# A change to a kernel

A Trainium2 kernel in raw Bass. Each change is traced through the code before it is run; then its result is given, and at the end why.

## The inputs

From the reference program:

~~~python
kernel_name = 'mk_decoder_postln_d1_seqx_r8_f8d048'
~~~

The reference program's inputs, by name, type and shape:

~~~text
x: float32 [32, 56, 128]
ctx_1024: float32 [32, 1500, 128]
L0_attn_Wq: float32 [128, 128]
L0_attn_Wk: float32 [128, 128]
L0_attn_Wv: float32 [128, 128]
L0_attn_Wo: float32 [128, 128]
L0_attn_Ww1: float32 [128, 8]
L0_attn_Ww2: float32 [8, 128]
L0_attn_Wb: float32 [128, 16]
L0_attn_Wf: float32 [128, 16]
L0_attn_delta: float32 [16]
L0_xattn_Wq: float32 [128, 128]
L0_xattn_bq: float32 [128]
L0_xattn_Wk: float32 [128, 128]
L0_xattn_bk: float32 [128]
L0_xattn_Wv: float32 [128, 128]
L0_xattn_bv: float32 [128]
L0_ffn_ln1_g: float32 [128]
L0_ffn_ln1_b: float32 [128]
L0_ffn_w_qkv: float32 [128, 384]
L0_ffn_b_qkv: float32 [384]
L0_ffn_w_o: float32 [128, 128]
L0_ffn_b_o: float32 [128]
L0_ffn_ln2_g: float32 [128]
L0_ffn_ln2_b: float32 [128]
L0_ffn_gate_w: float32 [128, 8]
L0_ffn_gate_b: float32 [8]
L0_ffn_W1: float32 [8, 128, 512]
L0_ffn_b1: float32 [8, 512]
L0_ffn_W2: float32 [8, 512, 128]
L0_ffn_b2: float32 [8, 128]
~~~

## The kernel

This version passes the check below. Parts that the changes do not touch are left out, as marked.

~~~python
from contextlib import ExitStack
import concourse.bass as bass
from concourse import mybir
F32 = mybir.dt.float32
F32R = mybir.dt.float32r
I32 = mybir.dt.int32
ALU = mybir.AluOpType
ACT = mybir.ActivationFunctionType
AX = mybir.AxisListType
NB, NS, D, H = 32, 56, 128, 16
HD = D // H
NT = NB // 2
TP = 2 * NS
NTOK = NB * NS
CH = 4
CW = NTOK // CH
# ... lines 17 to 20 left out
NCTX = 1500
NCC = 12
CR = NCTX // NCC
CE = 112
SLOTS = 5
QP = 120
# ... lines 27 to 41 left out
JT = CR % JL
# ... lines 43 to 45 left out
SCALE_D = float(D) ** -0.5
# ... lines 47 to 89 left out
    return 4 if live(i - 1, NT) else 0
def out_bank(n):
    return (5, 6, 7)[n] if n < 3 else 5 + (n + 1) % 2
def build(nc, a, out):
    ctx = ExitStack()
    with ctx:
        def sb(name, shape, dtype=F32):
            return ctx.enter_context(nc.sbuf_tensor(name, shape, dtype))
        def sem(name):
            return ctx.enter_context(nc.semaphore(name))
        ps = ctx.enter_context(nc.psum_tensor("ps", [128, 8, 512], F32))
        ident = sb("ident", [128, 128])
        blockones = sb("blockones", [128, 128])
        head_win = sb("head_win", [128, 28 + 128])
        fc_win = sb("fc_win", [128, 28 + 128])
        fc_neg = sb("fc_neg", [128, T8 * H])
# ... lines 106 to 111 stand in the diff
        wbf = sb("wbf", [D, 2 * H]); wb_rep = sb("wb_rep", [D, D]); wf_rep = sb("wf_rep", [D, D]); both_ones = wb_rep[0:TP, 0:6 * HD]
        delta = sb("delta", [D, 1])
        eps_ww = sb("eps_ww", [128, 1]); eps_ln = sb("eps_ln", [128, 1]); minus_half = sb("minus_half", [128, 1])
        xw = sb("xw", [D, 2, D])
        xwqk = sb("xwqk", [D, D]); xwvT = sb("xwvT", [D, D])
        wqkv = sb("wqkv", [D, 3 * D]); w_o = sb("w_o", [D, D]); gate_w = sb("gate_w", [D, NE])
        cols = sb("cols", [D, 9])
        BQ, BK, G1, B1, FQ, FK, FV, G2, B2 = (cols[:, i:i + 1] for i in range(9))
        rows = sb("rows", [1, 2 * D + NE])
        rows_b = sb("rows_b", [TP, 2 * D + NE])
        BVR, BOR, GBR = rows_b[:, 0:D], rows_b[:, D:2 * D], rows_b[:, 2 * D:]
        b1_nat = sb("b1_nat", [NE * FC, 128]); prep = sb("prep", [128, NE * FC + 3]); b1T = prep[:, 0:NE * FC]; b1e = sb("b1e", [128, 2, FC])
        b2_nat = sb("b2_nat", [NE, D])
        BQK, BKQ, BQB = (prep[:, NE * FC + i:NE * FC + i + 1] for i in range(3))
        w1r = sb("w1r", [D, 2, FF]); w2r = sb("w2r", [128, 2, FC, D])
        with nc.sbuf_tensor("early", [128, 2 * NTOK], F32) as early:
            pass
        xh = sb("xh", [D, NTOK], F32R); xl = sb("xl", [D, NTOK], F32R)
        with nc.sbuf_tensor("xT", [D, 4 * FF], F32) as xT:
            pass
        w1h = sb("w1h", [D, 2, FF], F32R); w1l = sb("w1l", [D, 2, FF], F32R)
        res = sb("res", [TP, NT, D])
        v_nat = sb("v_nat", [128, NT, D])
        acc = v_nat[0:TP]
        x2n = sb("x2n", [TP, NT, D])
        small = sb("small", [128, 4, 80])
        stage = sb("stage", [128, 4, 3, D]); xwk = stage[:, 0, 0, :]
        lg = sb("lg", [TP, NT, NE]); ew = sb("ew", [TP, NT, NE]); gt = sb("gt", [TP, 6, NT, NE])
        gs = sb("gs", [TP, 6, NT]); iota8 = sb("iota8", [TP, NE])
# ... lines 141 to 152 left out
        R1 = Region("R1", 7 * NTOK + 2 * NTOK)
        rest1 = sb("rest1", [128, R1.size])
        R2 = Region("R2", NK * NB * NS)
        hid = sb("hid", [128, 2, FC, CW]); rest2 = sb("rest2", [128, R2.size - 2 * FC * CW])
        qT, kT, wT, bwT, fcT, tmpA, tmpB = (R1.take(NTOK) for _ in range(7))
        halves = R1.at
        T_of = {"E": R1.take(HB * (NK - 2) * T8), "Q": R1.take(HB * (NK - 1) * T8), "F": early[:, 2 * HB * NS:2 * HB * NS + 784]}
        X_of = {"E": R1.take(HB * (NK - 2) * T8), "Q": R1.take(HB * (NK - 1) * T8), "F": early[:, 2 * HB * NS + 784:2 * HB * NS + 1568]}
        ve0 = R1.take(HB * (NK - 2) * T8)
        Tq = early[:, 0:2 * HB * NS].rearrange("p (r n) -> p r n", r=2)
        R1.restart(5 * NTOK)
        qxp = R1.take(HB * (NK - 1) * XQ).rearrange("p (b c t x) -> p b c t x", c=NK - 1, t=T8, x=4)
        E = R2.take(NK * NB * NS).rearrange("p (k n) -> p k n", k=NK)
        R1.restart(halves)
        pa = R1.take(2 * NK * 128).rearrange("p (r n) -> p r n", r=2)
        paT = R1.take(2 * NK * 128).rearrange("p (r n) -> p r n", r=2)
        vpa = early[:, 0:2 * 640].rearrange("p (r n) -> p r n", r=2)
        R1.restart(); R2.restart()
        ctxr = R1.take(SLOTS * 2 * NCC * D).rearrange("p (r b n) -> p r b n", r=SLOTS, b=2)
        ctx_end = R1.at
# ... lines 173 to 179 stand in the diff
        R1.restart(2 * NCC * D)
        hs = R1.take(4 * 2 * TP).rearrange("p (r b n) -> p r b n", r=4, b=2)
        qs = R1.take(2 * TP).rearrange("p (r n) -> p r n", r=2)
        km = R1.take(2 * 4 * TP).rearrange("p (r f n) -> p r f n", r=2, f=4)
        pf_at = R1.at
        pf = R1.take(2 * H * NS).rearrange("p (r n) -> p r n", r=2)
        pfT = R1.take(2 * 8 * QP).rearrange("p (r n) -> p r n", r=2)
        vpf = R1.take(4 * 2 * 384).rearrange("p (r b n) -> p r b n", r=4, b=2)
        ofT = R1.take(2 * TP).rearrange("p (r n) -> p r n", r=2)
        h2s = R1.take(4 * TP).rearrange("p (r n) -> p r n", r=4)
        ri = R1.take(2 * TP).rearrange("p (r n) -> p r n", r=2)
        xm = R1.take(2 * TP).rearrange("p (r n) -> p r n", r=2)
        w1m = R1.take(2 * FF).rearrange("p (r n) -> p r n", r=2)
        accT = R1.take(NTOK)
        R1.restart()
        wtd = R1.take(CW)
        R1.restart(pf_at)
        ewB = R1.take(2 * NTOK).rearrange("p (r n) -> p r n", r=2)
        vq = [qx[:, h * HB * (NK - 1) * T8:(h + 1) * HB * (NK - 1) * T8].rearrange("p (b c t) -> p b c t", c=NK - 1, t=T8) for h in range(2)]
# ... lines 199 to 202 left out
        fct8 = sb("fct8", [128, NB, NK])
        rowmax = sb("rowmax", [128, NB]); rowsum = sb("rowsum", [128, NK, NB]); rinv = sb("rinv", [128, NK, NB])
        qball = rowmax[0:QP, 0:NT]
        s_const = sem("s_const"); s_link = sem("s_link")
        s_x = sem("s_x"); s_w1 = sem("s_w1")
        s_rep = sem("s_rep")
        s_pe0 = sem("s_pe0"); s_ev0 = sem("s_ev0"); s_wk = sem("s_wk"); s_sq = sem("s_sq"); s_act0 = sem("s_act0"); s_dve0 = sem("s_dve0")
        s_T = sem("s_T"); s_U = sem("s_U"); s_X = sem("s_X"); s_K = sem("s_K"); s_Tq = sem("s_Tq"); s_S = sem("s_S")
        s_shift = sem("s_shift"); s_max = sem("s_max"); s_sub = sem("s_sub"); s_exp = sem("s_exp")
        s_sum = sem("s_sum"); s_rinv = sem("s_rinv"); s_mask = sem("s_mask"); s_ve = sem("s_ve"); s_vq = sem("s_vq")
        s_qx = sem("s_qx"); s_qb = sem("s_qb"); s_ex = sem("s_ex"); s_far = sem("s_far"); s_fe = sem("s_fe"); s_ne = sem("s_ne"); s_nf = sem("s_nf")
        s_first = sem("s_first")
        s_out = sem("s_out"); s_w2 = sem("s_w2"); s_prep = sem("s_prep"); s_prep_ev = sem("s_prep_ev")
        a_zero = sem("a_zero"); a_ps = sem("a_ps"); a_tr = sem("a_tr"); a_pt = sem("a_pt"); a_vp = sem("a_vp")
        a_pv = sem("a_pv"); a_o = sem("a_o"); a_wo = sem("a_wo"); a_y = sem("a_y"); a_st = sem("a_st"); a_mv = sem("a_mv")
        a_ln = sem("a_ln"); a_rs = sem("a_rs"); a_x1 = sem("a_x1"); a_xt = sem("a_xt"); a_xe = sem("a_xe"); a_rb = sem("a_rb")
        b_ctx = [sem(f"b_ctx{u}") for u in range(SLOTS)]
# ... lines 220 to 226 stand in the diff
        c_sc = sem("c_sc"); c_mx = sem("c_mx"); c_sub = sem("c_sub"); c_exp = sem("c_exp"); c_ri = sem("c_ri")
        c_ptr = sem("c_ptr"); c_pte = sem("c_pte"); c_pv = sem("c_pv"); c_o = sem("c_o"); c_wo = sem("c_wo")
        c_y = sem("c_y"); c_st = sem("c_st"); c_mv = sem("c_mv"); c_ln = sem("c_ln"); c_rs = sem("c_rs"); c_h = sem("c_h")
        c_ht = sem("c_ht"); c_hte = sem("c_hte"); c_xm = sem("c_xm"); c_xh = sem("c_xh"); c_xl = sem("c_xl"); c_gt = sem("c_gt"); c_lg = sem("c_lg"); c_acc = sem("c_acc")
        m_link = sem("m_link"); m_e = sem("m_e"); m_ew = sem("m_ew"); m_ewt = sem("m_ewt"); m_ewe = sem("m_ewe"); m_b2 = sem("m_b2"); m_ewk = sem("m_ewk"); m_ewb = [sem(f"m_ewb{u}") for u in range(2)]
        m_b1 = sem("m_b1"); m_acc0 = sem("m_acc0"); m_w = [sem(f"m_w{u}") for u in range(2)]; m_wo = [sem(f"m_wo{u}") for u in range(2)]; m_hid = sem("m_hid"); m_relu = sem("m_relu")
        m_out = sem("m_out"); m_acc = sem("m_acc"); m_wm = sem("m_wm"); m_wh = sem("m_wh"); m_wl = sem("m_wl");m_wt = sem("m_wt"); f_tr = sem("f_tr"); f_add = sem("f_add")
        f_st = sem("f_st"); f_mv = sem("f_mv"); f_ln = sem("f_ln"); f_rs = sem("f_rs")
        f_y = sem("f_y")
        qkeep = nc.dram_tensor("qkeep", (JL, 4, NTOK), F32, kind="Internal").ap()
        ewk = nc.dram_tensor("ewk", (NE, NTOK), F32, kind="Internal").ap()
        xflat = a["x"].rearrange("b n d -> (b n) d").rearrange("(i p) d -> p i d", p=TP)
        def tok(t):
            return t[:, 0:NTOK].rearrange("p (b n) -> p b n", n=NS)
        def groups(t, half):
# ... lines 242 to 256 left out
        def _(sp):
            sp.dma_start(res[:, :, :], xflat).then_inc(s_x, 16)
# ... lines 259 to 278 left out
            def context(i, u):
                sp.dma_start(ctxr[0:CE, u], ctx_v[i][0:CE]).then_inc(b_ctx[u], 16)
                sp.dma_start(ctxr[CE:CR, u], ctx_v[i][CE:CR]).then_inc(b_ctx[u], 16)
                if i < SLOTS:
                    sp.dma_start(ctxr[CR:128, u], ctx_v[i][0:128 - CR]).then_inc(b_ctx[u], 16)
            def keep_queries(h):
                sp.wait_ge(b_qxe, NT // 2 * (h + 1))
                ts = slice(h * (NTOK // 2), (h + 1) * (NTOK // 2))
                for k in range(4):
                    sp.dma_start(qkeep[:, k, ts], qx[JL * k:JL * k + JL, ts]).then_inc(b_qk[h], 16)
# ... lines 289 to 294 left out
            for i in range(NT):
                if i == SLOTS - 1:
# ... lines 297 to 301 left out
                if i == SLOTS:
                    keep_queries(1)
                    queries(2)
                if i >= SLOTS:
                    queries(i - 2)
                    sp.wait_ge(b_pv, i - SLOTS + 1)
                context(i, i % SLOTS)
# ... lines 309 to 319 left out
            def weights_of_tokens(e):
                sp.dma_start(ewB[:, e % 2, :], ewk[e].unsqueeze(0).broadcast_to([128, NTOK])).then_inc(m_ewb[e % 2], 16)
# ... lines 322 to 324 left out
            weights_of_tokens(0)
            weights_of_tokens(1)
            for e in range(2, NE):
                sp.wait_ge(m_wl, e - 1)
                first_matrix(e)
                sp.wait_ge(m_out, CH * (e - 1))
                second_matrix(e)
                sp.wait_ge(m_acc, (e - 1) * CH)
                weights_of_tokens(e)
            oflat = out.rearrange("b n d -> (b n) d").rearrange("(i p) d -> p i d", p=TP)
            for c in range(CH):
                sp.wait_ge(f_y, 4 * (c + 1))
                sp.dma_start(oflat[:, 4 * c:4 * c + 4, :], acc[:, 4 * c:4 * c + 4, :]).then_inc(s_out, 16)
            sp.wait_ge(s_out, 16 * CH)
        NW1 = 9 * 16
        NW2 = 20 * 16
# ... lines 341 to 347 stand in the diff
            def link(ins):
                links[0] += 1
                ins.then_inc(s_link, 1)
                pool.wait_ge(s_link, links[0])
            pool.memset(eps_ww[:, :], 1e-6)
            pool.memset(eps_ln[:, :], EPS)
            pool.memset(minus_half[:, :], -0.5)
            link(pool.memset(ident[:, :], 0.0))
            pool.affine_select(out=ident[:, :], in_=ident[:, :], compare_op=ALU.not_equal, fill=1.0,
                               base=0, pattern=[[-1, 128]], channel_multiplier=1).then_inc(s_const, 1)
            bo = blockones[:, :].rearrange("p (g d) -> p g d", d=HD)
            link(pool.memset(blockones[:, :], 1.0))
            link(pool.affine_select(out=bo, in_=bo, compare_op=ALU.is_ge, fill=0.0,
                                    base=0, pattern=[[-HD, H], [0, HD]], channel_multiplier=1))
            link(pool.affine_select(out=bo, in_=bo, compare_op=ALU.is_ge, fill=0.0,
                                    base=HD - 1, pattern=[[HD, H], [0, HD]], channel_multiplier=-1))
# ... lines 364 to 372 left out
                                    base=0, pattern=[[-4 * HD, 4], [0, T8], [-HD, 4]], channel_multiplier=1))
            link(pool.memset(causal8[:, :], 0.0))
            for g in range(4):
                tile = causal8[4 * T8 * g:4 * T8 * (g + 1), :]
                link(pool.affine_select(out=tile, in_=tile, compare_op=ALU.is_ge, fill=NEG,
                                        base=0, pattern=[[-4, T8]], channel_multiplier=1))
            link(pool.memset(half_mask[:, :], 1.0))
            link(pool.affine_select(out=half_mask[:, 0:HD], in_=half_mask[:, 0:HD], compare_op=ALU.is_ge, fill=0.0,
                                    base=NS - 1, pattern=[[0, HD]], channel_multiplier=-1))
            link(pool.affine_select(out=half_mask[:, HD:], in_=half_mask[:, HD:], compare_op=ALU.is_ge, fill=0.0,
                                    base=-NS, pattern=[[0, HD]], channel_multiplier=1))
            link(pool.tensor_copy(quad_mask[:, :], blockones[:, 0:4 * HD:HD]))
            for g in range(1, 4):
                link(pool.tensor_tensor(quad_mask[:, :], quad_mask[:, :], blockones[:, 4 * HD * g:4 * HD * (g + 1):HD], ALU.add))
            link(pool.iota(iota8[:, :], pattern=[[1, NE]], base=0, channel_multiplier=0, allow_small_or_imprecise_dtypes=True))
            link(pool.memset(edge[96:97, 0:64], 1.0))
# ... lines 389 to 394 stand in the diff
            pool.memset(E[:, :, :], 0.0).then_inc(s_const, 1)
            pool.wait_ge(s_dve0, 1)
            link(pool.memset(tmpB[:, :], 1.0))
            pool.memset(tmpB[:, 0:NTOK:NS], 0.0).then_inc(s_first, 1)
            def query_products(half, t):
                n = T8 * half + t
                if t > 0:
                    pool.wait_ge(s_K, NR * half + 3 * (t - 1) + 1)
                if n >= 2:
                    pool.wait_ge(s_S, n - 1)
                o = Tq[:, n % 2, 0:HB * NK * (t + 1)].rearrange("p (g j) -> p g j", j=t + 1)
                nc.gpsimd.tensor_tensor(o, groups(kT, half)[:, :, 0:t + 1],
                                        groups(qT, half)[:, :, t:t + 1].broadcast_to([128, HB * NK, t + 1]), ALU.mult).then_inc(s_Tq, 1)
            def decays(half, c):
                W = T8 * (c + 1)
                bs = slice(half * HB, (half + 1) * HB)
# ... lines 411 to 414 left out
                nc.gpsimd.tensor_tensor(e, e, tok(fcT)[:, bs, 0:W], ALU.add).then_inc(s_nf, 1)
# ... lines 416 to 427 left out
            def rstd(var, eps_sum, out, mv, ln, rs, j):
                pool.wait_ge(mv, j + 1)
                nc.gpsimd.tensor_tensor(eps_sum, var, eps_ln[0:TP, :], ALU.add).then_inc(ln, 1)
# ... lines 431 to 440 left out
            def body_a(i, u):
                if live(i, NT):
                    if past(i, 2):
                        pool.wait_ge(a_pv, i - 1)
                    pool.tensor_copy(vpa[0:QP, u % 2, :].rearrange("p (h c) -> p h c", c=5 * HD)[:, :, 0:HD],
                                     v_nat[0:QP, bass.ds(i, 1), :].rearrange("p i (h d) -> p (i h) d", d=HD)).then_inc(a_vp, 1)
# ... lines 447 to 450 left out
                if live(j, NT):
                    rstd(stat(u - 3, MV1 + 1), stat(u - 3, LN1), stat(u - 3, RS1), a_mv, a_ln, a_rs, j)
                j = i - 4
                if live(j, NT):
                    pool.wait_ge(a_x1, j + 1)
                    nc.gpsimd.tensor_tensor(res[:, bass.ds(j, 1), :].rearrange("p i d -> p (i d)"), stage[0:TP, (u - 4) % 4, 1, :], BVR,
                                            ALU.add).then_inc(a_rb, 1)
            pipeline(pool, NT, 4, 12, 4, body_a)
            def body_b(i):
                j = i - 2
                if 0 <= j < NT:
                    x2 = stage[0:TP, j % 4, 1, :]
                    var = stat(j, MV1 + 1)
                    pool.wait_ge(b_mv, j + 1)
                    nc.gpsimd.tensor_tensor(stat(j, LN1), var, eps_ln[0:TP, :], ALU.add).then_inc(b_ln, 1)
                    nc.gpsimd.tensor_scalar(stat(j, LN2), var, 1.0 + EPS, EPS * EPS, ALU.mult, ALU.add).then_inc(b_ln, 1)
                    pool.wait_ge(b_ln, 2 * (j + 1))
                    nc.gpsimd.tensor_tensor(stat(j, RS1, 2), stat(j, LN1, 2), minus_half[0:TP, :].broadcast_to([TP, 2]),
                                            ALU.pow).then_inc(b_rs, 1)
                    pool.wait_ge(b_x2, j + 1)
                    nc.gpsimd.tensor_tensor(res[:, j, :], x2, BOR, ALU.add).then_inc(b_rb, 1)
# ... lines 472 to 480 left out
            def rstd_last(c):
                four = slice(4 * c, 4 * c + 4)
                pool.wait_ge(f_mv, 4 * (c + 1))
                nc.gpsimd.tensor_tensor(gs[:, 1, four], gt[:, 1, four, 1], eps_ln[0:TP, :].broadcast_to([TP, 4]), ALU.add).then_inc(f_ln, 1)
# ... lines 485 to 487 left out
                for i in range(4 * c, 4 * c + 4 if c < CH - 1 else 4 * c):
                    nc.gpsimd.tensor_scalar(acc[:, i, :], acc[:, i, :], gt[:, 1, i, 0:1], gs[:, 2, i:i + 1],
                                            ALU.subtract, ALU.mult).then_inc(f_y, 1)
            def body_c(i, u):
# ... lines 492 to 494 left out
                if live(i, NT):
                    pool.wait_ge(b_hte, i + 1)
# ... lines 497 to 502 left out
                if live(j, NT):
                    rstd(stat(u - 5, MV1 + 1), stat(u - 5, LN1), stat(u - 5, RS1), c_mv, c_ln, c_rs, j)
                    pool.wait_ge(c_y, j + 1)
                    pool.wait_ge(b_rb, 2 * NT)
                    nc.gpsimd.tensor_tensor(acc[:, bass.ds(j, 1), :].rearrange("p i d -> p (i d)"), stage[0:TP, (u - 5) % 4, 0, :],
                                            x2n[:, bass.ds(j, 1), :].rearrange("p i d -> p (i d)"), ALU.add).then_inc(c_acc, 1)
# ... lines 509 to 528 left out
        def _(act):
            def chunk(t, c):
                return t[:, c * CW:(c + 1) * CW]
            for c in range(CH):
                act.wait_ge(s_pe0, 1 + c)
                nc.scalar.copy(chunk(xT, c), ps[:, c, 0:CW]).then_inc(s_ev0, 1)
            for c in range(CH):
                act.wait_ge(s_pe0, 5 + c)
                nc.scalar.copy(tmpA[0:HD, c * CW:(c + 1) * CW], ps[0:HD, 4 + c, 0:CW]).then_inc(s_ev0, 1)
            for c in range(CH):
                act.wait_ge(s_pe0, 13 + c)
                nc.scalar.activation(chunk(bwT, c), ps[:, 4 + c, 0:CW], ACT.Exp, scale=-1.0).then_inc(s_ev0, 1)
# ... lines 541 to 547 left out
            nc.scalar.activation(tmpB[:, :], tmpB[:, :], ACT.Exp, scale=-0.5).then_inc(s_act0, 1)
            act.wait_ge(s_act0, 1)
            nc.scalar.activation(bwT[:, :], bwT[:, :], ACT.Exp, scale=-1.0).then_inc(s_act0, 1)
# ... lines 551 to 554 left out
            for half in range(2):
                nc.scalar.copy(vq[half], chunks(qT, half)[:, :, 1:, :]).then_inc(s_vq, 1)
            act.wait_ge(s_w1, NW1)
            for c in range(CH):
                act.wait_ge(s_pe0, 29 + c)
                nc.scalar.activation(chunk(fcT, c), ps[:, 4 + c, 0:CW], ACT.Identity, bias=delta[:, :]).then_inc(s_ev0, 1)
# ... lines 561 to 563 left out
            nc.scalar.activation(tmpA[:, :], tmpA[:, :], ACT.Exp, scale=-1.0).then_inc(s_act0, 1)
# ... lines 565 to 567 left out
            nc.scalar.copy(fct8[:, :, :], ps[:, 6, 0:NB * NK].rearrange("p (b k) -> p b k", k=NK)).then_inc(s_prep_ev, 1)
            for c in range(CH):
                act.wait_ge(s_prep, 2 + c)
                nc.scalar.copy(chunk(fcT, c), ps[:, 7 - c % 2, 0:CW]).then_inc(s_prep_ev, 1)
            act.wait_ge(s_prep, 6)
            nc.scalar.copy(xwqk[:, :], ps[:, 7, 0:D])
            nc.scalar.copy(xwvT[:, :], ps[:, 7, D:2 * D])
            nc.scalar.copy(prep[:, :], ps[:, 7, 2 * D:2 * D + NE * FC + 3]).then_inc(s_prep_ev, 1)
            act.wait_ge(s_prep, 7)
            nc.scalar.copy(rows_b[:, :], ps[0:TP, 6, 0:2 * D + NE]).then_inc(s_prep_ev, 1)
            for j in range(CH):
                act.wait_ge(s_prep, 8 + j)
                nc.scalar.copy(v_nat[0:QP, 4 * j:4 * j + 4, :].rearrange("p i d -> p (i d)"), ps[0:QP, 7 - j % 2, :]).then_inc(s_prep_ev, 1)
# ... lines 581 to 593 left out
            def near_logits(half):
# ... lines 595 to 598 left out
                for c in range(NK):
                    nc.scalar.copy(E[:, c, half * HB * NS:(half + 1) * HB * NS].rearrange("p (b j) -> p b j", j=NS)[:, :, T8 * c:T8 * (c + 1)],
                                   src[:, :, c, :]).then_inc(s_ne, 1)
            def far_out(half, u):
# ... lines 603 to 606 left out
                nc.scalar.copy(tok(to)[:, batches(half, q), 0:W],
# ... lines 608 to 633 left out
            def body_a(i, u):
                far_outs(i, 0)
                if live(i, NT):
# ... lines 637 to 639 left out
                    nc.scalar.copy(paT[0:QP, u % 2, :],
                                   ps[0:QP, probs_bank(i, u):probs_bank(i, u) + 2, :].rearrange("p b n -> p (b n)")[:, 0:NK * 128])\
# ... lines 642 to 650 left out
                if live(j, NT):
# ... lines 652 to 654 left out
                    nc.scalar.activation(qx[:, bass.ts(j, TP)], ps[:, 7, 128:128 + TP], ACT.Identity, bias=BQK).then_inc(b_qxe, 1)
                j = i - 1
                if live(j, NT):
                    act.wait_ge(a_pv, j + 1)
                    if past(j, 2):
                        act.wait_ge(a_wo, j - 1)
                    nc.scalar.copy(oTa[:, (u - 1) % 2, :].rearrange("p (b n) -> p b n", b=2), ps[:, 4:6, 0:NS]).then_inc(a_o, 1)
                far_outs(i, 2)
                j = i - 4
                if live(j, NT):
                    act.wait_ge(a_xt, j + 1)
                    nc.scalar.copy(xT[:, bass.ts(j, TP)], ps[:, 7, 0:TP]).then_inc(a_xe, 1)
            pipeline(act, NT, 5, 12, 4, body_a)
            def turned_probs(j, r):
                act.wait_ge(b_ptr, 3 * j + r + 1)
                if r == 0 and j >= 2:
                    act.wait_ge(b_pv, j - 1)
                nc.scalar.copy(pxT[0:CR, j % 2, r * 4 * QP:(r + 1) * 4 * QP], ps[0:CR, 4 + (3 * j + r) % 2, 0:4 * QP])\
                    .then_inc(b_pta, 1)
# ... lines 674 to 690 stand in the diff
                j = i - 3
                if 0 <= j < NT:
                    act.wait_ge(b_ht, j + 1)
                    nc.scalar.activation(xT[:, j * TP:(j + 1) * TP], ps[:, 6, 0:TP], ACT.Identity, bias=B1,
                                         scale=G1).then_inc(b_hte, 1)
                j = i - 1
                if 0 <= j < NT:
                    turned_probs(j, 1)
                    turned_probs(j, 2)
                if i < NT:
                    act.wait_ge(b_nb, i + 1)
                    if i >= 2:
                        act.wait_ge(b_ptr, 3 * (i - 1))
                    nc.scalar.activation(px[0:QP, i % 2].rearrange("p c (g n) -> p g c n", n=JL),
                                         ps[0:QP, 0:4, 0:SW].rearrange("p g (c n) -> p g c n", n=JL), ACT.Exp, bias=stat(i, NBI, 1, QP),
                                         scale=SCALE_D, accum_out=stat(i, DEN, 1, QP)).then_inc(b_exp, 1)
            def upper_act(e):
# ... lines 708 to 711 left out
                nc.scalar.copy(b1e[:, u, :], b1T[:, e * FC:(e + 1) * FC]).then_inc(m_b1, 1)
# ... lines 713 to 717 left out
                nc.scalar.copy(w1h[:, u, :], w1m[:, u, :]).then_inc(m_wh, 1)
# ... lines 719 to 727 left out
            def second_bias_act(c):
                act.wait_ge(m_b2, c + 1)
                nc.scalar.copy(accT[:, c * CW:(c + 1) * CW], ps[:, 0, 0:CW]).then_inc(m_acc0, 1)
            def body_c(i, u):
                if live(i, NT):
# ... lines 733 to 735 left out
                    nc.scalar.activation(qs[:, u % 2, :], ps[:, 0, 0:TP], ACT.Identity, bias=FQ).then_inc(c_q, 1)
                j = i - 5
                if live(j, NT):
# ... lines 739 to 742 left out
                    nc.scalar.activation(h2s[:, (u - 5) % 4, :], ps[:, 0, 0:TP], ACT.Identity, bias=B2,
                                         scale=G2).then_inc(c_hte, 1)
                j = i - 2
                if live(j, NT):
# ... lines 747 to 749 left out
                    nc.scalar.copy(pfT[0:TP, u % 2, :].rearrange("p (k n) -> p k n", k=2), ps[0:TP, 5:7, 0:4 * QP]).then_inc(c_pte, 1)
                j = i - 1
                if live(j, NT):
                    act.wait_ge(c_sub, j + 1)
                    p = pf[0:QP, (u - 1) % 2, :]
                    nc.scalar.activation(p, p, ACT.Exp, scale=SCALE_HD).then_inc(c_exp, 1)
                j = i - 6
                if live(j, NT):
                    act.wait_ge(c_xm, j + 1)
                    nc.scalar.copy(xh[:, bass.ts(j, TP)], xm[:, u % 2, :]).then_inc(c_xh, 1)
# ... lines 760 to 782 left out
        def _(dve):
            dve.wait_ge(s_const, 1)
            dve.tensor_reduce(rowmax[:, 0:T8], ident[:, :].rearrange("p (h d) -> p d h", d=HD), AX.X, ALU.add).then_inc(s_mask, 1)
# ... lines 786 to 792 left out
            for c in range(CH):
# ... lines 794 to 796 left out
                dve.tensor_tensor(cols_of(tmpB, c), cols_of(wT, c), cols_of(wT, c), ALU.mult).then_inc(s_sq, 1)
# ... lines 798 to 802 left out
            dve.tensor_tensor(wT[:, :], wT[:, :], tmpB[:, :], ALU.mult).then_inc(s_dve0, 1)
            dve.wait_ge(s_dve0, 1)
            def beta_w():
                dve.wait_ge(s_act0, 3)
                dve.scalar_tensor_tensor(bwT[:, :], bwT[:, :], 2.0, wT[:, :], ALU.mult, ALU.mult).then_inc(s_dve0, 1)
                dve.wait_ge(s_dve0, 2)
            def gates():
# ... lines 810 to 813 left out
                dve.tensor_tensor_scan(fcT[:, :], tmpB[:, :], tmpA[:, :], 0.0, ALU.mult, ALU.add).then_inc(s_dve0, 1)
# ... lines 815 to 820 left out
            def products(n):
# ... lines 822 to 829 left out
                dve.tensor_tensor(four_d(T_of[kind], kind, step, width_of(kind, step)), target, w.broadcast_to(shape),
                                  ALU.mult).then_inc(s_T, 1)
            def reflect(n):
# ... lines 833 to 838 left out
                dve.tensor_tensor(x, four_d(two, kind, step, size), bw.broadcast_to(shape), ALU.mult).then_inc(s_X, 1)
# ... lines 840 to 845 left out
            def maxima(half, c):
# ... lines 847 to 854 left out
                dve.tensor_tensor(m, m, f, ALU.add).then_inc(s_shift, 1)
# ... lines 856 to 859 left out
            def sums(half, c):
# ... lines 861 to 863 left out
                dve.tensor_reduce(rowsum[:, c, bs], logits_of(half, c), AX.X, ALU.add).then_inc(s_sum, 1)
                dve.wait_ge(s_sum, n + 1)
                dve.reciprocal(rinv[:, c, bs], rowsum[:, c, bs]).then_inc(s_rinv, 1)
            def spread_queries(lo, hi):
                dve.wait_ge(s_K, 2 * NR)
                dve.wait_ge(s_far, 10 if hi == 4 else NU)
                dve.tensor_tensor(qxp[:, :, lo - 1:hi - 1].rearrange("p b c t x -> p b (c t) x"),
                                  vq[1][:, :, lo - 1:hi - 1, :].rearrange("p b c t -> p b (c t)").unsqueeze(3).broadcast_to([128, HB, 3 * T8, 4]),
                                  quad_mask[:, :].unsqueeze(1).unsqueeze(1).broadcast_to([128, HB, 3 * T8, 4]), ALU.mult).then_inc(s_qb, 1)
# ... lines 873 to 889 left out
            def turn(i, b):
                if b == 0:
                    dve.wait_ge(b_ctx[i % SLOTS], 32 * (i // SLOTS) + 48)
                    if i >= 2:
                        dve.wait_ge(b_sc, i - 1)
                dve.transpose(cT[:, i % 2, b].rearrange("p c k n -> p (c k n)"), ctxr[:, i % SLOTS, b, :]).then_inc(b_tr, 1)
            def body_a(i, u):
# ... lines 897 to 901 left out
                if live(i, NT):
# ... lines 903 to 908 left out
                    dve.tensor_tensor(pa[:, u % 2, :].rearrange("p (k b j) -> p k b j", k=NK, b=2)[:, :, :, 0:NS],
                                      E[:, :, bass.ts(i, TP)].rearrange("p k (b j) -> p k b j", b=2),
                                      rinv[:, :, bass.ts(i, 2)].unsqueeze(3).broadcast_to([128, NK, 2, NS]),
                                      ALU.mult).then_inc(a_ps, 1)
# ... lines 913 to 916 left out
                if live(j, NT):
# ... lines 918 to 921 left out
                    dve.tensor_scalar(x1, y, stat(u - 4, MV1), stat(u - 4, RS1), ALU.subtract, ALU.mult).then_inc(a_x1, 1)
                j = i - 3
                if live(j, NT):
                    y = stage[0:TP, (u - 3) % 4, 0, :]
                    dve.wait_ge(a_wo, j + 1)
                    dve.tensor_tensor(y, ps[0:TP, 6, 0:D], res[:, bass.ds(j, 1), :].rearrange("p i d -> p (i d)"), ALU.add).then_inc(a_y, 1)
                    dve.wait_ge(a_y, j + 1)
                    dve.bn_stats(stat(u - 3, ST1, 6), y).then_inc(a_st, 1)
                    dve.wait_ge(s_prep_ev, NPREP)
                    dve.wait_ge(a_st, j + 1)
                    dve.bn_aggr(stat(u - 3, MV1, 2), stat(u - 3, ST1, 6)).then_inc(a_mv, 1)
                for c in range(NK):
                    if at(i, (1, 1, 2, 3, 5, 6, 7)[c]):
                        sums(1, c)
            pipeline(dve, NT, 4, 12, 4, body_a)
            dve.wait_ge(s_prep_ev, 6)
            dve.wait_ge(b_qbm, 1)
            dve.tensor_scalar(qball[:, :], ps[0:QP, 6, 0:NT], BQB[0:QP], None, ALU.add).then_inc(b_qb, 1)
            def body_b(i):
                if i + 1 < NT:
                    turn(i + 1, 0)
                    turn(i + 1, 1)
                j = i - 1
                if 0 <= j < NT:
                    dve.wait_ge(b_exp, j + 1)
                    dve.reciprocal(stat(j, RDN, 1, QP), stat(j, DEN, 1, QP)).then_inc(b_rd, 1)
                j = i - 2
# ... lines 949 to 955 stand in the diff
                    dve.bn_aggr(stat(j, MV1, 2), stat(j, ST1, 6)).then_inc(b_mv, 1)
                if i < NT:
                    dve.wait_ge(b_sc, i + 1)
                    dve.tensor_reduce(stat(i, MX, 1, QP), ps[0:QP, 0:4, 0:SW], AX.XY, ALU.max).then_inc(b_mx, 1)
                    if i == 0:
                        dve.wait_ge(b_qb, 1)
                    dve.wait_ge(b_mx, i + 1)
                    dve.tensor_scalar(stat(i, M2, 1, QP), stat(i, MX, 1, QP), qball[:, i:i + 1], None, ALU.add).then_inc(b_m2, 1)
                    dve.wait_ge(b_m2, i + 1)
                    dve.tensor_scalar(stat(i, NBI, 1, QP), stat(i, M2, 1, QP), qball[:, i:i + 1], -SCALE_D,
                                      ALU.subtract, ALU.mult).then_inc(b_nb, 1)
                if 0 <= j < NT:
                    dve.wait_ge(b_rs, j + 1)
                    if j >= 4:
                        dve.wait_ge(b_rb, 2 * (j - 3))
                        dve.wait_ge(b_ht, j - 3)
                    dve.tensor_scalar(x2, y, stat(j, MV1), stat(j, RS1), ALU.subtract, ALU.mult).then_inc(b_x2, 1)
                    dve.tensor_scalar(h, y, stat(j, MV1), stat(j, RS2), ALU.subtract, ALU.mult).then_inc(b_h, 1)
# ... lines 974 to 981 left out
            def body_c(i, u):
                if live(i, NT):
# ... lines 984 to 986 left out
                    dve.scalar_tensor_tensor(km[:, u % 2, :, :], ps[:, 0, TP:2 * TP].unsqueeze(1).broadcast_to([128, 4, TP]), FK,
                                             quad_mask[:, :].unsqueeze(2).broadcast_to([128, 4, TP]), ALU.add, ALU.mult)\
# ... lines 989 to 993 left out
                    dve.tensor_tensor(vpf[0:TP, u % 4, :, :].rearrange("p b (k c) -> p b k c", c=48)[:, :, :, 0:2 * HD],
                                      ps[0:TP, 0, 2 * TP:2 * TP + 2 * D].rearrange("p (b k c) -> p b k c", b=2, c=2 * HD),
                                      half_mask[:, :].unsqueeze(1).unsqueeze(1).broadcast_to([TP, 2, 8, 2 * HD]),
                                      ALU.mult).then_inc(c_vp, 1)
                j = i - 4
                y, h = stage[0:TP, u % 4, 0, :], stage[0:TP, u % 4, 2, :]
                if live(j, NT):
# ... lines 1001 to 1004 left out
                    dve.tensor_tensor(y, ps[0:TP, 7, 128:256], res[:, bass.ds(j, 1), :].rearrange("p i d -> p (i d)"), ALU.add).then_inc(c_y, 1)
                    dve.wait_ge(c_y, j + 1)
                    dve.bn_stats(stat(u, ST1, 6), y).then_inc(c_st, 1)
                    dve.wait_ge(s_prep_ev, NPREP)
                    dve.wait_ge(c_st, j + 1)
                    dve.bn_aggr(stat(u, MV1, 2), stat(u, ST1, 6)).then_inc(c_mv, 1)
# ... lines 1011 to 1018 left out
                def gate_logits():
                    if live(i - 6, NT):
                        dve.wait_ge(c_gt, i - 5)
                        dve.tensor_tensor(lg[:, bass.ds(i - 6, 1), :].rearrange("p i d -> p (i d)"), ps[0:TP, gate_bank(i), 480:480 + NE],
                                          GBR, ALU.add).then_inc(c_lg, 1)
                j = i - 1
                p = pf[0:QP, (u - 1) % 2, :]
                if not live(j, NT):
                    gate_logits()
                if live(j, NT):
                    sc = ps[0:QP, 1:5, 0:4 * NS].rearrange("p g (h j) -> p g h j", j=NS)
                    dve.wait_ge(c_sc, j + 1)
                    dve.tensor_reduce(stat(u - 1, HMX, H, QP).rearrange("p (g h) -> p g h", g=4), sc, AX.X, ALU.max).then_inc(c_mx, 1)
# ... lines 1032 to 1035 left out
                    dve.tensor_tensor(p.rearrange("p (g h j) -> p g h j", g=4, j=NS), sc,
                                      stat(u - 1, HMX, H, QP).rearrange("p (g h) -> p g h", g=4).unsqueeze(3)
                                      .broadcast_to([QP, 4, 4, NS]), ALU.subtract).then_inc(c_sub, 1)
                j = i - 3
                if live(j, NT):
# ... lines 1041 to 1046 left out
                    dve.tensor_tensor(ofT[:, w, :], ps[:, 7, 0:TP], ri[:, w, :], ALU.mult).then_inc(c_o, 1)
                j = i - 4
                if live(j, NT):
# ... lines 1050 to 1052 left out
                    dve.tensor_scalar(h, y, stat(u, MV1), stat(u, RS1), ALU.subtract, ALU.mult).then_inc(c_h, 1)
# ... lines 1054 to 1068 left out
            def largest(logits, top, one):
                link(dve.tensor_reduce(top, logits, AX.X, ALU.max))
                link(dve.tensor_tensor(eq, logits, wide(top), ALU.is_equal))
                link(dve.scalar_tensor_tensor(val, eq, -float(NE), iota_w, ALU.mult, ALU.add))
# ... lines 1073 to 1075 left out
            link(dve.scalar_tensor_tensor(l2, one1, NEG, lg[:, :, :], ALU.mult, ALU.add))
# ... lines 1077 to 1079 left out
            link(dve.tensor_scalar(gs[:, 2, :], gs[:, 4, :], 1.0, None, ALU.add))
            link(dve.reciprocal(gs[:, 3, :], gs[:, 2, :]))
            link(dve.tensor_tensor(gs[:, 2, :], gs[:, 4, :], gs[:, 3, :], ALU.mult))
            link(dve.tensor_tensor(one1, one1, wide(gs[:, 3, :]), ALU.mult))
            link(dve.tensor_tensor(one2, one2, wide(gs[:, 2, :]), ALU.mult))
            dve.tensor_tensor(ew[:, :, :], one1, one2, ALU.add).then_inc(m_ew, 1)
            stats = gt[:, 2:4, :, :].rearrange("p k i e -> p (k i e)")
            def last_sums(c):
# ... lines 1088 to 1090 left out
                dve.tensor_tensor(t, t, ps[0:TP, 7 * (c % 2), :].rearrange("p (i d) -> p i d", d=D), ALU.add).then_inc(f_add, 1)
# ... lines 1092 to 1097 left out
            def weigh(n):
# ... lines 1099 to 1105 left out
                dve.tensor_tensor(wtd[:, :], ps[:, out_bank(n), 0:CW], ewB[:, e % 2, cs], ALU.mult).then_inc(m_wt, 1)
# ... lines 1107 to 1109 left out
                dve.tensor_tensor(accT[:, cs], accT[:, cs], wtd[:, :], ALU.add).then_inc(m_acc, 1)
# ... lines 1111 to 1131 left out
            for i in range(NT - 4, NT):
                dve.wait_ge(f_rs, CH)
                dve.wait_ge(f_mv, NT)
                dve.tensor_scalar(acc[:, i, :], acc[:, i, :], gt[:, 1, i, 0:1], gs[:, 2, i:i + 1],
                                  ALU.subtract, ALU.mult).then_inc(f_y, 1)
        @block.tensor
        def _(pe):
            pe.wait_ge(s_const, 1)
            pe.wait_ge(s_x, 16)
            for c in range(CH):
                for i in range(4):
                    last = pe.transpose(ps[:, c, i * TP:(i + 1) * TP], res[:, 4 * c + i, :], ident[0:TP, 0:TP])
# ... lines 1144 to 1160 left out
            def preparation(g):
# ... lines 1162 to 1172 left out
                elif g == 5:
# ... lines 1174 to 1176 left out
                    pe.transpose(ps[:, bank, D:2 * D], xw[:, 1, :], ident[:, :])
                    pe.transpose(ps[:, bank, 2 * D:own], b1_nat[:, :], ident[0:NE * FC, 0:NE * FC])
# ... lines 1179 to 1184 left out
                else:
                    for i in range(4 * (g - 7), 4 * (g - 6)):
                        for b in range(2):
                            mm = pe.matmul(ps[64 * b:QP if b else 64, bank, i % 4 * D:(i % 4 + 1) * D],
# ... lines 1189 to 1200 left out
            def reduce_S(half, t):
                n = T8 * half + t
                if t == 0:
                    if half == 1:
                        pe.wait_ge(s_ne, NK)
                    for bank, lo, hi in ((4, 0, 64), (5, 64, HB * NK)):
                        pe.matmul(ps[:, bank, 0:(hi - lo) * T8].rearrange("p (g j) -> p g j", j=T8), ident[:, :],
# ... lines 1208 to 1260 left out
            def body_a(i, u):
# ... lines 1262 to 1264 left out
                if live(i, NT):
# ... lines 1266 to 1272 left out
                    for k in range(NK):
                        mm = pe.transpose(ps[0:QP, probs_bank(i, u) + k // 4, (k % 4) * 128:(k % 4 + 1) * 128],
                                          pa[:, u % 2, k * 128:k * 128 + QP], ident[:, :])
# ... lines 1276 to 1307 left out
                if live(j, NT):
# ... lines 1309 to 1311 left out
                    pe.transpose(ps[:, 7, 0:TP], stage[0:TP, (u - 4) % 4, 1, :], ident[0:TP, 0:TP]).then_inc(a_xt, 1)
# ... lines 1313 to 1336 left out
                for b in range(2):
                    mm = pe.matmul(ps[64 * b:64 * b + NS, 3, 0:SW].rearrange("p (c n) -> p c n", n=JL)[:, :, JT:], edge[96:97, 0:NS],
                                   edge[96:97, 64:64 + 3 * NCC].rearrange("p (c n) -> p c n", c=NCC), start=False, stop=True,
                                   tile_position=(96, 64 * b))
                mm.then_inc(b_sc, 1)
            def probs_b(j, r):
                n = 3 * j + r
                if r == 0:
                    pe.wait_ge(b_exp, j + 1)
                if n >= 2:
                    pe.wait_ge(b_pta, n - 1)
                for k in range(4):
                    c = 4 * r + k
                    mm = pe.transpose(ps[:, 4 + n % 2, k * QP:(k + 1) * QP], px[0:QP, j % 2, c, :],
                                      ident[0:QP, 0:QP])
                mm.then_inc(b_ptr, 1)
# ... lines 1353 to 1363 stand in the diff
            def body_b(i):
# ... lines 1365 to 1373 stand in the diff
                    scores_b(i, 1)
                if 0 <= r < NT:
                    pe.wait_ge(b_h, r + 1)
                    if r >= 1:
                        pe.wait_ge(b_hte, r)
                    pe.transpose(ps[:, 6, 0:TP], stage[0:TP, r % 4, 2, :], ident[0:TP, 0:TP]).then_inc(b_ht, 1)
                if 0 <= p < NT:
                    probs_b(p, 1)
                if live_i:
# ... lines 1383 to 1388 stand in the diff
                    beyond_b(i)
                if 0 <= p < NT:
                    outputs_b(p, 0)
                    probs_b(p, 2)
                    outputs_b(p, 1)
                    outputs_b(p, 2)
            def hidden(n):
                e, c = turn_of(n)
                pe.wait_ge(m_wl, e + 1)
                pe.wait_ge(m_wh, e + 1)
                for f in range(FC):
                    if n >= 1:
                        pe.wait_ge(m_relu, FC * (n - 1) + f + 1)
                    for part, (w, x) in enumerate(((w1h, xh), (w1h, xl), (w1l, xh))):
                        mm = pe.matmul(ps[:, 1 + f, 0:CW], w[:, e % 2, f * 128:(f + 1) * 128],
                                       x[:, c * CW:(c + 1) * CW], start=(part == 0), stop=(part == 2))
# ... lines 1405 to 1416 left out
            def rows_again(c):
# ... lines 1418 to 1420 left out
                for k in range(4):
                    mm = pe.transpose(ps[0:TP, 7 * (c % 2), k * D:(k + 1) * D], accT[:, (4 * c + k) * TP:(4 * c + k + 1) * TP], ident[:, :])
# ... lines 1423 to 1431 left out
            def body_c(i, u):
# ... lines 1433 to 1437 left out
                if at(i, 2):
                    pe.wait_ge(b_hte, NT)
                if at(i, 3):
                    pe.wait_ge(b_y, NT)
# ... lines 1442 to 1474 left out
                if live(j, NT):
# ... lines 1476 to 1483 left out
                    pe.transpose(ps[:, 0, 0:TP], stage[0:TP, (u - 5) % 4, 2, :], ident[0:TP, 0:TP]).then_inc(c_ht, 1)
                j = i - 2
                if live(j, NT):
# ... lines 1487 to 1489 left out
                    for k in range(8):
                        mm = pe.transpose(ps[0:TP, 5 + k // 4, (k % 4) * QP:(k % 4 + 1) * QP], pf[0:QP, v, k * TP:(k + 1) * TP],
                                          ident[0:QP, 0:QP])
# ... lines 1493 to 1502 left out
                if live(j, NT):
# ... lines 1504 to 1510 left out
                    for b in range(2):
                        for s in range(2):
                            for g in range(4):
                                k = 2 * g + s
                                mm = pe.matmul(ps[32 * g:32 * g + 32, 7, 256 + b * NS:256 + (b + 1) * NS],
                                               both_ones[:, (1 - s) * 2 * HD:(1 - s) * 2 * HD + 32],
                                               pfT[0:TP, w, k * QP + 64 * b:k * QP + 64 * b + NS],
                                               start=(s == 0), stop=(s == 1), tile_position=(0, 32 * g))
                    for b in range(2):
                        for s in range(2):
                            for g in range(4):
                                k = 2 * g + s
                                mm = pe.matmul(ps[32 * g:32 * g + 32, 7, b * NS:(b + 1) * NS],
                                               vpf[0:TP, (u - 3) % 4, b, g * 96 + s * 32:g * 96 + s * 32 + 32],
                                               pfT[0:TP, w, k * QP + 64 * b:k * QP + 64 * b + NS],
# ... lines 1526 to 1538 left out
            def spread_pe(c):
                for i in range(4):
                    mm = pe.transpose(ps[0:NE, 7 * (1 - c % 2), i * TP:(i + 1) * TP], ew[:, 4 * c + i, :], ident[0:TP, 0:TP])
# ... lines 1542 to 1596 left out
~~~

## The check

Each version is built for the chip and then run in the instruction-level simulator with its race detector on. The run must end, and the outputs must be finite and agree with the reference within bounds. A version can fail by a data race, a semaphore race, a deadlock, NaN or inf, wrong values, a read of memory that it has not written, or a refusal by the build. The simulator fills memory that was never written with NaN and refuses most reads of bytes that still belong to an earlier tile.

## Change 1, to the kernel above

~~~diff
--- before.py
+++ after.py
@@ -106,6 +106,7 @@
         causal8 = sb("causal8", [128, T8])
         half_mask = sb("half_mask", [TP, 2 * HD])
         quad_mask = sb("quad_mask", [128, 4])
+        packed = sb("packed", [QP, TP])
         edge = sb("edge", [128, TP]); ones_row = edge[0:1, :]
         wq = sb("wq", [D, D]); wk = sb("wk", [D, D]); wv = sb("wv", [D, D]); wo = sb("wo", [D, D])
         ww1 = sb("ww1", [D, HD]); ww2 = sb("ww2", [HD, D])
@@ -173,7 +174,7 @@
         cT = R2.take(2 * 2 * NCC * D).rearrange("p (r b c k n) -> p r b c k n", r=2, b=2, c=NCC, n=JL)
         px = R2.take(2 * 4 * SW).rearrange("p (r c m) -> p r c m", r=2, m=4 * JL)
         pxT = R2.take(2 * NCC * QP).rearrange("p (r n) -> p r n", r=2)
-        qx = sb("qx", [D, NTOK]); onx = sb("onx", [QP, 2, D])
+        qx = sb("qx", [D, NTOK])
         ewT = qx[0:NE, :]
         qtr = sb("qtr", [D, 2, 4, TP]); oxT = sb("oxT", [D, 2, TP])
         oTa = oxT
@@ -220,7 +221,7 @@
         b_qx = sem("b_qx"); b_qxe = sem("b_qxe"); b_qbm = sem("b_qbm"); b_qb = sem("b_qb"); b_qk = [sem(f"b_qk{u}") for u in range(2)]
         b_qte = [sem(f"b_qte{u}") for u in range(2)]; b_tr = sem("b_tr"); b_sc = sem("b_sc"); b_mx = sem("b_mx"); b_m2 = sem("b_m2")
         b_nb = sem("b_nb"); b_exp = sem("b_exp"); b_ptr = sem("b_ptr"); b_pta = sem("b_pta"); b_pv = sem("b_pv")
-        b_rd = sem("b_rd"); b_on = sem("b_on"); b_ont = sem("b_ont"); b_one = sem("b_one"); b_wv = sem("b_wv"); b_y = sem("b_y")
+        b_rd = sem("b_rd"); b_on = sem("b_on"); b_one = sem("b_one"); b_wv = sem("b_wv"); b_y = sem("b_y")
         b_st = sem("b_st"); b_mv = sem("b_mv"); b_ln = sem("b_ln"); b_rs = sem("b_rs"); b_x2 = sem("b_x2")
         b_h = sem("b_h"); b_ht = sem("b_ht"); b_hte = sem("b_hte"); b_rb = sem("b_rb")
         c_zero = sem("c_zero"); c_ones = sem("c_ones"); c_hs = sem("c_hs"); c_qkv = sem("c_qkv"); c_q = sem("c_q"); c_km = sem("c_km"); c_vp = sem("c_vp")
@@ -341,7 +342,7 @@
         def stat(u, lo, n=1, rows=TP):
             return small[0:rows, u % 4, lo:lo + n]
         ST1, MV1, LN1, LN2, RS1, RS2 = 0, 6, 8, 9, 10, 11
-        MX, M2, NBI, DEN, RDN, HMX, HSM, HRI = 20, 21, 22, 23, 24, 26, 42, 58
+        MX, M2, NBI, DEN, RDN, RDT, HMX, HSM, HRI = 20, 21, 22, 23, 24, 25, 26, 42, 58
         @block.gpsimd
         def _(pool):
             links = [0]
@@ -389,6 +390,8 @@
             link(pool.memset(edge[96:97, 64:64 + 3 * NCC], NEG))
             pool.memset(ones_row, 1.0).then_inc(s_const, 1)
             pool.wait_ge(s_mask, 1)
+            pool.tensor_copy(packed[:, :].rearrange("p (b n) -> p b n", b=2),
+                             ident[0:QP, :].rearrange("p (b n) -> p b n", b=2)[:, :, 0:NS])
             for v in (ve0, ve1):
                 pool.tensor_copy(v.rearrange("p (n t) -> p n t", t=T8), rowmax[:, 0:T8].unsqueeze(1).broadcast_to([128, HB * (NK - 2), T8]))\
                     .then_inc(s_ve, 1)
@@ -674,17 +677,10 @@
             def body_b(i):
                 j = i - 2
                 if 0 <= j < NT:
-                    act.wait_ge(b_rd, j + 1)
                     act.wait_ge(b_pv, j + 1)
                     if j >= 2:
-                        act.wait_ge(b_ont, j - 1)
-                    nc.scalar.activation(onx[:, j % 2, :], ps[0:QP, 7, 0:D], ACT.Identity,
-                                         scale=stat(j, RDN, 1, QP)).then_inc(b_on, 1)
-                    act.wait_ge(b_ont, j + 1)
-                    if j >= 2:
                         act.wait_ge(b_wv, j - 1)
-                    nc.scalar.copy(oxT[:, j % 2, :].rearrange("p (b n) -> p b n", b=2),
-                                   ps[:, 7, 128:256].rearrange("p (b n) -> p b n", b=2)[:, :, 0:NS]).then_inc(b_one, 1)
+                    nc.scalar.copy(oxT[:, j % 2, :].rearrange("p (b n) -> p b n", b=2), ps[:, 6:8, 128:128 + NS]).then_inc(b_one, 1)
                 j = i - 1
                 if 0 <= j < NT:
                     turned_probs(j, 0)
@@ -949,7 +945,9 @@
                 y, x2, h = (stage[0:TP, j % 4, k, :] for k in range(3))
                 if 0 <= j < NT:
                     dve.wait_ge(b_wv, j + 1)
-                    dve.tensor_tensor(y, ps[0:TP, 7, 256:384], res[:, j, :], ALU.add).then_inc(b_y, 1)
+                    dve.tensor_copy(stat(j, RDT), ps[0:TP, 7, 384:385]).then_inc(b_on, 1)
+                    dve.wait_ge(b_on, j + 1)
+                    dve.scalar_tensor_tensor(y, ps[0:TP, 7, 256:384], stat(j, RDT), res[:, j, :], ALU.mult, ALU.add).then_inc(b_y, 1)
                     dve.wait_ge(b_y, j + 1)
                     dve.bn_stats(stat(j, ST1, 6), y).then_inc(b_st, 1)
                     dve.wait_ge(b_st, j + 1)
@@ -1353,11 +1351,11 @@
             def outputs_b(j, q):
                 pe.wait_ge(b_pta, 3 * j + q + 1)
                 if q == 0 and j >= 1:
-                    pe.wait_ge(b_y, j)
+                    pe.wait_ge(b_one, j)
                 for c in range(4 * q, 4 * q + 4):
                     for b in range(2):
-                        mm = pe.matmul(ps[64 * b:64 * b + NS, 7, 0:D], pxT[0:CR, j % 2, c * QP + 64 * b:c * QP + 64 * b + NS],
-                                       ctxr[0:CR, j % SLOTS, b, c * D:(c + 1) * D],
+                        mm = pe.matmul(ps[:, 6 + b, 128:128 + NS], ctxr[0:CR, j % SLOTS, b, c * D:(c + 1) * D],
+                                       pxT[0:CR, j % 2, c * QP + 64 * b:c * QP + 64 * b + NS],
                                        start=(c == 0), stop=(c == NCC - 1))
                 if q == 2:
                     mm.then_inc(b_pv, 1)
@@ -1365,9 +1363,6 @@
                 live_i, p, q, r = i < NT, i - 1, i - 2, i - 3
                 if live_i:
                     scores_b(i, 0)
-                if 0 <= q < NT:
-                    pe.wait_ge(b_on, q + 1)
-                    pe.transpose(ps[:, 7, 128:128 + QP], onx[:, q % 2, :], ident[0:QP, 0:QP]).then_inc(b_ont, 1)
                 if 0 <= p < NT:
                     probs_b(p, 0)
                 if live_i:
@@ -1383,6 +1378,10 @@
                     scores_b(i, 2)
                 if 0 <= q < NT:
                     pe.wait_ge(b_one, q + 1)
+                    pe.wait_ge(b_rd, q + 1)
+                    if q >= 1:
+                        pe.wait_ge(b_y, q)
+                    pe.matmul(ps[0:TP, 7, 384:385], packed[:, :], stat(q, RDN, 1, QP), start=True, stop=True)
                     pe.matmul(ps[0:TP, 7, 256:384], oxT[:, q % 2, :], xwvT[:, :], start=True, stop=True).then_inc(b_wv, 1)
                 if live_i:
                     scores_b(i, 3)
~~~

### Trace

1. The diff, in order.
- `packed` [QP, TP] = [120, 112] is added in SBUF; `onx` is dropped.
- `b_ont` is dropped, and `b_on` gets a new producer.
- `RDT` = 25 becomes a new column of `small`.
- Pool copies parts of `ident` into `packed` after `s_mask`.
- ACT `body_b` loses the scaled copy to `onx`. One copy now reads `ps[:, 6:8, 128:184]` into `oxT`.
- DVE `body_b` reads `ps[0:TP, 7, 384:385]` into `stat(j, RDT)` and applies it in a `scalar_tensor_tensor`.
- `outputs_b` writes transposed results into banks 6 and 7, columns 128:184. Its wait on `b_y` becomes one on `b_one`.
- PE `body_b` drops the transpose of `onx`, waits `b_rd` and `b_y`, and adds a one-column matmul into bank 7, column 384.

2. Space. `packed` takes 112·4 = 448 bytes per partition and `onx` gave back 2·128·4 = 1024. The total shrinks, so it closes.

3. Column 25. `RDN` is 24 and `HMX` starts at 26, 16 wide, up to 42. Column 25 lies between them and within 80. It closes.

4. Contents and order of `packed`. `ident[0:QP, :]` split as (2, 64) and cut to 56 gives `packed[p, 56b+n] = 1` exactly where p = 64b+n. All 120×112 elements are written. Is `ident` complete? `pool.wait_ge(s_mask, 1)` follows a DVE reduction that itself waited for `s_const` and read `ident`, so it is. The copy carries no increment, but the next Pool copies on 128 partitions carry `s_ve`. Each Q7 core takes its share of instructions in turn, and completion needs all eight cores, so that later increment covers the copy. PE reads `packed` only after DVE and Pool have exchanged many semaphores in phase a. It closes.

5. Shapes in `outputs_b`. lhsT is `ctxr[0:125, …, 128 columns]` and rhs is `pxT[0:125, 56 columns]`. The output is [128, 56], in bank 6 for b = 0 and bank 7 for b = 1. Each operand starts at partition 0. ACT copies [128, 2, 56] into `oxT` seen as (2, 56). The layout matches `oxT` as lhsT with M = 112.

6. Accumulation bits. The groups are open from `outputs_b(p, 0)` to `outputs_b(p, 2)`. The only other PE work between is `probs_b(p, 2)`, in bank 4 or 5. The `ht` transpose (bank 6) and the `packed` and `xwvT` matmuls (bank 7) come before the group opens. No foreign `start=True` clears bits in the middle. In bank 7 the column-384 matmul and the `xwvT` matmul are single-shot, and a start clears bits, not data. It closes.

7. Scaling. `RDN` holds 120 rows and `packed` selects the 112 real ones. Rows 56 to 63 enter with weight zero, so a NaN there would spread. `DEN` there is a sum of exponentials of (score − row maximum), about 1 or more when the stale scores are finite. The lines that write those scores are left out. Nothing printed makes them non-finite, and the old scaled copy used the same rows. No fault is shown. Dividing after the product with `xwvT` is algebraically the same, because the factor is per token.

8. Legality and local waits. The `scalar_tensor_tensor` has one PSUM tensor, an SBUF pointer scalar and an SBUF tensor, which is allowed. `stat(j, RDT)` is written with `b_on` and waited for before its use. The PSUM column is ready because `b_wv` sits on the later matmul, and the Trainium skill's TensorE page states that MATMULs complete in program order.

9. Deadlock. At i = 5, q = 3: PE waits `b_one` 4 (ACT, which needs `b_pv` 4 from PE body 4), `b_rd` 4 (DVE body 4) and `b_y` 3 (DVE body 4, after `b_wv` 3). All come from earlier work. First trip, i = 2, q = 0: `b_one` 1, `b_rd` 1, no `b_y`. Last trip, i = 17: `b_one` 16, `b_rd` 16, `b_y` 15. No cycle in the printed lines.

10. Reuse by bytes. Columns 128:184 are rewritten after `b_one` j. Columns 256:385 are rewritten after `b_y` q. `oxT` slot j % 2 is rewritten after `b_wv` j−1. `RDN` of slot q % 4 is rewritten four tiles later, after DVE has passed `b_wv`. No bytes conflict.

11. Bank 7 by bank. Old `outputs_b(p, 0)` waited `b_y` p, so DVE had finished reading the projection of q = p−1 before PE wrote the bank again. Now it waits `b_one` p, which PE already met before the `xwvT` matmul. At i = 5: PE raises `b_wv` to 4, runs `scores_b(5, 3)` and `beyond_b(5)`, then writes `ps[:, 7, 128:184]` for tile 4. DVE after `b_wv` 4 reads `ps[0:TP, 7, 384:385]` and `ps[0:TP, 7, 256:384]` for tile 3. Does another wait order them? `b_pta` 13 comes from ACT's `turned_probs(4, 0)`, which needs `b_ptr`, not `b_y` 4. The waits in `scores_b` are left out, but DVE signals `b_mx` and `b_nb` for tile 5 only after `b_sc` 6, which `beyond_b(5)` raises, so those cannot stand in. No printed line orders the pair.

12. Bank 6 by bank. ACT `body_b(5)` runs the `oxT` copy for tile 3, `turned_probs(4, 0)`, then the `b_hte` read of `ps[:, 6, 0:TP]` for tile 2. PE's `outputs_b(4, 0)` needs only `b_pta` 13, raised before that read, and `b_one` 4. So it may write bank 6 while ACT reads columns 0:112. In the other direction, the `ht` transpose of tile 2 waits `b_h` 3 and `b_hte` 2. Neither tells PE that ACT has finished reading `ps[:, 6, 128:184]` for tile 3, whose `b_one` 4 PE waits for only further down. Before the change bank 6 carried only the `ht` transpose in this loop.

13. Does disjointness of columns excuse it? The Trainium skill's PSUM page says the hazard is bank × quadrant: TensorE writing while another engine reads raises a collision even at disjoint columns. All the accesses here share quadrants. The check names a PSUM bank conflict as a race.

14. Weighing. Data, scale, counts and space close. The unordered pairs are bank 7 (PE write against DVE read) and bank 6 (PE write against ACT read, both ways). Bank 6 can be met first, at i = 3, when `ht` and the copy of tile 1 overlap. Bank 7 is possible from i = 2. Byte-level ordering is complete, so a detector that ignores banks would let it pass. The forecast is a PSUM bank conflict.

Verdict before the run: it fails with a data race (chance of passing: 35 in 100).

### Result

The version failed with a data race.

~~~text
PsumBankConflict: PSUM bank conflict (core 0): DVE READ(ps) and the earlier PE WRITE(ps) both use PSUM bank 7, partitions 0-31, and nothing orders them: the earlier instruction is PE instruction #2468 and engine DVE is only synchronized with PE instructions through #2456.
Prior Instruction I-7123 :  PE Matmult out=[dt.float32@ps_set+3712:[[4096, 128], [1, 56]]] in=[dt.float32@R2_set+10720:[[12544, 125], [1, 56]], dt.float32@R1_set+4608:[[16128, 125], [1, 128]]] start_tensor_calc=True stop_tensor_calc=False tile_size=(128, 128) tile_position=(0, 0) 
Current Instruction I-3092 : DVE TensorCopy wait:S[b_wv]>=1 out=[dt.float32@small_set+25:[[320, 112], [1, 1]]] in=[dt.float32@ps_set+3968:[[4096, 112], [1, 1]]]  update:S[b_on]++1
~~~

## Trying a fix

Step 11 found it: `I-7123` is `outputs_b(1, 0)` writing bank 7 at +3712 (column 128), `I-3092` DVE's tile 0 read of column 384 after `b_wv` 1. The repair must restore the `b_y` wait and also guard step 12's bank 6 pairs with `b_hte` and `b_one`.

~~~diff
--- before.py
+++ after.py
@@ -1352,5 +1352,7 @@
                 pe.wait_ge(b_pta, 3 * j + q + 1)
                 if q == 0 and j >= 1:
-                    pe.wait_ge(b_one, j)
+                    pe.wait_ge(b_y, j)
+                if q == 0 and j >= 2:
+                    pe.wait_ge(b_hte, j - 1)
                 for c in range(4 * q, 4 * q + 4):
                     for b in range(2):
@@ -1370,4 +1372,5 @@
                 if 0 <= r < NT:
                     pe.wait_ge(b_h, r + 1)
+                    pe.wait_ge(b_one, min(r + 2, NT))
                     if r >= 1:
                         pe.wait_ge(b_hte, r)
~~~

`b_y` j puts the bank 7 write after DVE's reads; `b_hte` j-1 and `b_one` r+2 separate PE from ACT's two bank 6 reads. Each awaited event needs only PE work already issued: `b_wv` j, `b_ht` j-1, and `b_pv` r+2 from the previous body, so no cycle appears. `min` covers the last trip, where r+2 would exceed NT. Values, counts at phase ends and space stay. The remaining risk is a conflict in left-out lines, or wrong values that the stop hid. Chance of passing: 85 in 100.

The patched version passed the check.

The run confirms that the bank 7 conflict is gone and that no other fault stops the check; the patched version was not run on a chip. The patch cures the fault and keeps the change. It gives up overlap of PE's writes with other engines' reads in banks 6 and 7. The bank 6 waits, which no run tested alone, are not proven needed: no printed line orders those pairs without them, but the waits in `scores_b` are left out. In place of the new `b_one` wait, the `ht` transpose could move below the existing one; no run tried that.

## Why change 1 failed

The rule is the PSUM page's: two engines using one PSUM bank and quadrant must be ordered, whatever the columns. Before the change, `pe.wait_ge(b_y, j)` protected bank 7, and bank 6 carried only the `ht` transpose in this loop. The change put `pe.wait_ge(b_one, j)` in its place, which orders PE after ACT's copy but not after DVE's reads.

A chip is exposed too: the same page says a TensorE write overlapping a VectorE read there raises an error, with mostly wrong data read. An overlap on a chip was not run.

The trace in hindsight. The forecast was right, and step 11 decided it, though traced there at tiles 3 and 4 while the message shows tiles 0 and 1.

Step 14 is false if "Bank 6 can be met first, at i = 3" means before bank 7: its own next sentence puts bank 7 at i = 2. Step 13 is false in "The check names a PSUM bank conflict as a race": the check lists a data race and does not mention banks; only the result shows that a bank conflict is counted as one.

Step 11 did not see the waits in `scores_b`; the message confirms that nothing ordered the pair it names. Step 7 left the stale score rows open; the patched version keeps the scaling and came out finite and right, which closes it for the simulator. Step 12's bank 6 fault is likely real but has no message; the patched version orders it both ways.

To carry over. When a change moves a matmul's output into a PSUM bank that another engine reads or writes, or swaps the wait guarding that bank, check that the waits together order it against every other engine's accesses to the same bank and quadrant, even at disjoint columns.
